# A change to a kernel

A Trainium2 kernel in raw Bass. Each change is traced through the code before it is run; then its result is given, and at the end why.

## The inputs

From the reference program:

~~~python
kernel_name = 'mk_perceiver_d1_seqx_r2_0cf77b'
~~~

The reference program's inputs, by name, type and shape:

~~~text
x: float32 [64, 32, 512]
ctx_1024: float32 [64, 257, 512]
L0_xattn_Wq: float32 [512, 512]
L0_xattn_Wk: float32 [512, 512]
L0_xattn_Wv: float32 [512, 512]
L0_xattn_Wo: float32 [512, 512]
L0_attn_Wq: float32 [2048, 512]
L0_attn_Wk: float32 [2048, 512]
L0_attn_Wv: float32 [2048, 512]
L0_attn_Wo: float32 [512, 2048]
L0_attn_lambda_q1: float32 [8, 128]
L0_attn_lambda_k1: float32 [8, 128]
L0_attn_lambda_q2: float32 [8, 128]
L0_attn_lambda_k2: float32 [8, 128]
L0_attn_rms_scale: float32 [256]
L0_ffn_gate_w: float32 [2, 512]
L0_ffn_w1: float32 [2, 512, 2048]
L0_ffn_b1: float32 [2, 2048]
L0_ffn_w2: float32 [2, 2048, 512]
L0_ffn_b2: float32 [2, 512]
L0_ffn_sw1: float32 [512, 2048]
L0_ffn_sb1: float32 [2048]
L0_ffn_sw2: float32 [2048, 512]
L0_ffn_sb2: float32 [512]
~~~

## The kernel

This version passes the check below. Parts that the changes do not touch are left out, as marked.

~~~python
from contextlib import ExitStack
import math
import concourse.bass as bass
from concourse import mybir
ALU = mybir.AluOpType
ACT = mybir.ActivationFunctionType
AX = mybir.AxisListType
F32 = mybir.dt.float32
F32R = mybir.dt.float32r
BF16 = mybir.dt.bfloat16
U32 = mybir.dt.uint32
P = 128
# ... lines 13 to 21 left out
GROUPS = TOKENS // GROUP
GT = GROUP // P
# ... lines 24 to 36 left out
CHUNKS_PER_EXPERT = HIDDEN // HC
# ... lines 38 to 593 left out
def block_c(nc, sb, pb, sem, io, x, ident, xt_hi, xt_lo):
# ... lines 595 to 725 left out
    def stages(eng, stage):
# ... lines 727 to 731 left out
        for g in range(1, GROUPS):
            stage(HEADS - 1, g, final=True)
    with nc.Block() as block:
# ... lines 735 to 745 left out
        def _(gp):
# ... lines 747 to 749 left out
            def stage(h, g, first=False, final=False):
# ... lines 751 to 753 left out
                if g == GROUPS - 1 and not final:
# ... lines 755 to 759 left out
        def _(act):
# ... lines 761 to 793 left out
            def stage(h, g, first=False, final=False):
# ... lines 795 to 805 left out
                if g == GROUPS - 1 and not final:
# ... lines 807 to 813 left out
                if g == GROUPS - 1 and not final:
# ... lines 815 to 821 left out
        def _(pe):
# ... lines 823 to 885 left out
            def stage(h, g, first=False, final=False):
# ... lines 887 to 911 left out
        def _(dve):
# ... lines 913 to 956 left out
            def stage(h, g, first=False, final=False):
# ... lines 958 to 1034 left out
def rotated(eng, outer, inner, stage):
# ... lines 1036 to 1041 left out
    for b in range(1, inner):
        stage(outer - 1, b, final=True)
def shared_ffn(nc, sb, pb, sem, name, x, xt_hi, xt_lo, b1_all, weights, io, k0, chunk0, chunks, extra):
# ... lines 1045 to 1050 left out
    o_added = sem(name + "_o_added")
    O_CREDIT = 2
    last = k0 > 0
    def beside(engine, eng, point, plain=True):
        if plain and engine in extra:
            extra[engine](eng, point, o_added, O_CREDIT)
    with nc.Block() as block:
# ... lines 1058 to 1068 left out
        def _(gp):
            def stage(c, g, first=False, final=False):
                for m in range(HT):
                    hid.pool_lo(gp, c * GROUPS + g, m, g % 2)
                beside("gpsimd", gp, g, first or final)
# ... lines 1074 to 1077 left out
        def _(act):
            def stage(c, g, first=False, final=False):
# ... lines 1080 to 1084 left out
                if g == GROUPS - 1 and not (final and last):
                    w1.split_hi(act, c + k0 + 1, shared=k0 > 0)
                beside("scalar", act, g, first or final)
# ... lines 1088 to 1091 left out
        def _(pe):
            def output(c, n, g):
# ... lines 1094 to 1096 left out
                for s in range(GT):
                    pe.wait_ge(o_added, GT * n + s + 1)
                    three_pass(pe, out_ps[s % 2][:, :], hid.terms(g % 2, s, w2)).then_inc(o_done, 1)
            def stage(c, g, first=False, final=False):
# ... lines 1101 to 1106 left out
                beside("tensor", pe, g, first or final)
# ... lines 1108 to 1113 left out
        def _(dve):
            def add(n, g):
                for s in range(GT):
                    dve.wait_ge(o_done, GT * n + s + 1)
                    dve.tensor_tensor(x[:, g * GT + s, :], out_ps[s % 2][:, :], x[:, g * GT + s, :], ALU.add).then_inc(o_added, 1)
                    beside("vector", dve, "step", chunks == 1)
            def stage(c, g, first=False, final=False):
# ... lines 1121 to 1132 left out
                if g == GROUPS - 1 and not (final and last):
# ... lines 1134 to 1136 left out
                beside("vector", dve, g, first or final)
            dve.sem_inc(o_added, O_CREDIT)
# ... lines 1139 to 1142 left out
def block_d(nc, sb, pb, sem, io, x, ident, xt_hi, xt_lo):
# ... lines 1144 to 1266 left out
    with ExitStack() as part:
# ... lines 1268 to 1296 left out
        def sync_beside(sp, point, o_added, credit):
            if point == "start":
# ... lines 1299 to 1307 left out
        def pool_beside(gp, point, o_added, credit):
            def load(g):
                gp.dma_start(rows_now[:, :, :], rows_v[:, g * GT:(g + 1) * GT, :]).then_inc(dispatch_loaded, 16)
            if point == "start":
                gp.memset(ones[:, :], 1.0).then_inc(slot_consts_loaded, 16)
                load(0)
            if point == 0:
# ... lines 1315 to 1317 left out
            if point in range(GROUPS):
                gp.wait_ge(dispatch_loaded, 16 * (point + 1))
                for s in range(GT):
                    t = point * GT + s
                    gp.indirect_dma_start(io["xn_slots"], bass.IndirectOffsetOnAxis(slots[:, t:t + 1], 0), rows_now[:, s, :], None)\
                        .then_inc(scattered, 16)
                if point + 1 < GROUPS:
                    gp.wait_ge(scattered, 16 * GT * (point + 1))
                    load(point + 1)
# ... lines 1327 to 1330 left out
            if point == "end":
                gp.wait_ge(w1.lo_ready, 2)
                w1.gather(gp, io["w1"], w_index[:, 0, 1:2])
        def scalar_beside(act, point, o_added, credit):
            if point == "start":
                act.wait_ge(score_step, 2)
                act.activation(gate_all[:, :, :], gate_all[:, :, :], ACT.Exp).then_inc(gate_exp, 1)
            if point == "end":
                act.wait_ge(idle_done, 2)
                act.activation(idle[1][:, :], idle_ps[1][:, :], ACT.Copy).then_inc(idle_read, 1)
        def tensor_beside(pe, point, o_added, credit):
            if point == 0:
# ... lines 1343 to 1346 left out
            if point == "end":
# ... lines 1348 to 1350 left out
        def vector_beside(dve, point, o_added, credit):
# ... lines 1352 to 1367 left out
            if point == "step":
                idle_sum(next(idle_tiles))
            own_step, own_base = own_start, 0
            if point == "start":
# ... lines 1372 to 1388 left out
            if point == 0:
# ... lines 1390 to 1400 left out
                chained(dve.tensor_copy(slots[:, :], slot_f[:, :]))
                dve.tensor_copy(free_slots[:, :], free_f[:, :])
                chained(dve.tensor_scalar(w_index_f[:, :, :], is_second[:, :, 0:1].broadcast_to([P, SLOT_GROUPS, CHUNKS_PER_EXPERT]),
                                          float(CHUNKS_PER_EXPERT * P), None, ALU.mult))
                chained(dve.tensor_tensor(w_index_f[:, :, :], w_index_f[:, :, :],
                                          w_base.unsqueeze(1).broadcast_to([P, SLOT_GROUPS, CHUNKS_PER_EXPERT]), ALU.add))
                dve.tensor_copy(w_index[:, :, :], w_index_f[:, :, :]).then_inc(slots_ready, 1)
                for g in range(SLOT_GROUPS):
                    ins = dve.tensor_scalar(b1_slots[:, g, :, :], b1_all[:, 0:CHUNKS_PER_EXPERT, :], is_second[:, g, 1:2],
                                            None, ALU.mult)
                chained(ins)
                for g in range(SLOT_GROUPS):
                    ins = dve.scalar_tensor_tensor(b1_slots[:, g, :, :], b1_all[:, CHUNKS_PER_EXPERT:2 * CHUNKS_PER_EXPERT, :],
                                                   is_second[:, g, 0:1], b1_slots[:, g, :, :], ALU.mult, ALU.add)
                chained(ins)
        own_start, own_slots = sem("own_start"), sem("own_slots")
        extra = {"sync": sync_beside, "gpsimd": pool_beside, "scalar": scalar_beside, "tensor": tensor_beside,
                 "vector": vector_beside}
        shared_ffn(nc, psb, ppb, sem, "s0", x, xt_hi, xt_lo, b1_all, weights, io, 0, SHARED0, 1, extra)
    with ExitStack() as part:
        def psb(name, shape, dt=F32):
            return part.enter_context(nc.sbuf_tensor(name, shape, dt))
        def ppb(name, shape, dt=F32):
            return part.enter_context(nc.psum_tensor(name, shape, dt))
        hid = Hidden("r", psb, ppb, sem)
        C = CHUNKS_PER_EXPERT
        STAGES = SLOT_GROUPS * C
        xs = psb("xs_hi", [P, KT, GROUP], F32R), psb("xs_lo", [P, KT, GROUP], F32R)
        b1_now = [psb(f"r_b1_now{i}", [P, HT]) for i in range(2)]
        index_now = [psb(f"index_now{i}", [P, 1], U32) for i in range(2)]
        expert_now = psb("expert_now", [P, 2])
        turned = ppb("r_turned", [P, KT, P])
        out_ps = [ppb(f"r_out_ps{i}", [P, D]) for i in range(GT)]
        turn_done = sem("r_turn_done")
        xs_hi_ready = sem("xs_hi_ready")
        xs_lo_ready = sem("xs_lo_ready")
        b1_ready = sem("r_b1_ready")
        index_ready = [sem(f"index_ready{i}") for i in range(2)]
        o_done = sem("r_o_done")
        o_read = sem("r_o_read")
        READ_CREDIT = GT
        idle_chain = sem("idle_chain")
        out_stored = sem("out_stored")
        gather_turn = sem("gather_turn")
        last_but_one = sem("last_but_one")
        with nc.Block() as block:
            @block.sync
            def _(sp):
                def store(g):
                    sp.wait_ge(idle_chain, g * 2 + 2)
                    sp.dma_start(out_slots_v[:, bass.ds(g * GT, GT), :], rows_now[:, :, :]).then_inc(out_stored, 16)
                def load(g):
                    sp.dma_start(rows_now[:, :, :], slots_v[:, bass.ds(g * GT, GT), :]).then_inc(rows_loaded, 16)
                sp.wait_ge(turn_done, GT)
                load(1)
                with sp.Fori(0, SLOT_GROUPS - 2) as g:
                    store(g)
                    sp.wait_ge(out_stored, g * 16 + 16)
                    load(g + 2)
                store(SLOT_GROUPS - 2)
                sp.wait_ge(w1.lo_ready, STAGES + 1)
                w1.load(sp, io["w1"], SHARED0 + 1)
                sp.wait_ge(w2.lo_ready, STAGES + 1)
                w2.load(sp, io["w2"], SHARED0 + 1)
                store(SLOT_GROUPS - 1)
                sp.wait_ge(out_stored, 16 * SLOT_GROUPS)
            @block.gpsimd
            def _(gp):
                def stage(g, c, first=False, final=False):
                    n = g * C + c
                    for m in range(HT):
                        hid.pool_lo(gp, n, m, c % 2)
                        if m == 1:
                            gp.wait_ge(index_ready[1], n + 1)
                            gp.sem_inc(gather_turn, 1)
                            w2.gather(gp, io["w2"], index_now[1][:, :])
                    if not (final and c >= C - 2):
                        gp.wait_ge(index_ready[0], n + 1)
                        gp.sem_inc(gather_turn, 1)
                        w1.gather(gp, io["w1"], index_now[0][:, :])
# ... lines 1481 to 1488 stand in the diff
                    n = g * C + c
                    for m in range(HT):
# ... lines 1491 to 1500 stand in the diff
            @block.tensor
            def _(pe):
                def turn(g, s, first=False):
                    if not first or s:
                        pe.wait_ge(xs_lo_ready, g * GT + s)
                    for k in range(KT):
                        mm = pe.transpose(turned[:, k, :], rows_now[:, s, k * P:(k + 1) * P], ident[:, :])
                    mm.then_inc(turn_done, 1)
                def output(n, g, c, turning=False, mark=False):
                    pe.wait_ge(w2.lo_ready, n + 2)
                    pe.wait_ge(hid.lo_ready, HT * n + HT)
                    if turning:
                        pe.wait_ge(rows_loaded, 16 * (g + 2))
                    for s in range(GT):
                        if turning:
                            turn(g + 1, s)
                        if c == 0:
                            pe.wait_ge(o_read, GT * g + s + 1)
                        mm = three_pass(pe, out_ps[s][:, :], hid.terms(c % 2, s, w2), start=c == 0, stop=c == C - 1)
                        if c == C - 1:
                            mm.then_inc(o_done, 1)
                    if mark:
                        mm.then_inc(last_but_one, 1)
                def stage(g, c, first=False, final=False):
                    n = g * C + c
                    pe.wait_ge(w1.lo_ready, n + 2)
                    if c == 0:
                        pe.wait_ge(xs_lo_ready, g * GT + GT)
                    for m in range(HT):
                        hid.product(pe, n, m, w1, lambda k: (xs[0][:, k, :], xs[1][:, k, :]), first)
                    if not first:
                        output(n - 1, g if c else g - 1, (c - 1) % C, turning=c == C - 1 and not final,
                               mark=c == C - 1 and final)
                pe.wait_ge(rows_loaded, 16)
                for s in range(GT):
                    turn(0, s, first=True)
                rotated(pe, SLOT_GROUPS, C, stage)
# ... lines 1538 to 1545 stand in the diff
                def biases(n, g, c):
                    dve.tensor_scalar(b1_now[c % 2][:, :], b1_slots[:, bass.ds(g, 1), c, :].rearrange("p a n -> p (a n)"), 1.0, None, ALU.mult)\
                        .then_inc(b1_ready, 1)
                def index(i, g, c):
                    dve.tensor_scalar(index_now[i][:, :], w_index[:, bass.ds(g, 1), c], 1.0, None, ALU.mult).then_inc(index_ready[i], 1)
                def evacuate(g):
                    dve.tensor_copy(expert_now[:, :], is_second[:, bass.ds(g, 1), :].rearrange("p a n -> p (a n)"))\
                        .then_inc(idle_chain, 1)
                    dve.wait_ge(idle_chain, g * 2 + 1)
                    for s in range(GT):
                        dve.wait_ge(o_done, g * GT + s + 1)
                        dve.scalar_tensor_tensor(rows_now[:, s, :], idle[1][:, :], expert_now[:, 1:2], out_ps[s][:, :],
                                                 ALU.mult, ALU.add).then_inc(o_read, 1)
                    dve.wait_ge(o_read, g * GT + GT + READ_CREDIT)
                    for s in range(GT):
                        ins = dve.scalar_tensor_tensor(rows_now[:, s, :], idle[0][:, :], expert_now[:, 0:1], rows_now[:, s, :],
                                                       ALU.mult, ALU.add)
                    ins.then_inc(idle_chain, 1)
                def stage(g, c, first=False, final=False):
                    n = g * C + c
                    dve.wait_ge(b1_ready, n + 1)
                    for m in range(HT):
                        hid.vector_relu(dve, n, m, b1_now[c % 2], first)
                        if m == 1:
                            if not first:
# ... lines 1571 to 1589 stand in the diff
                evacuate(SLOT_GROUPS - 1)
    routed_in = [rows_now, sb("routed_in", [P, GT, D])]
    fetched = [sem(f"fetched{i}") for i in range(2)]
    routed_added = sem("routed_added")
    stored = sem("stored")
    out_v = io["out"].rearrange("(t p) d -> p t d", p=P)
    rest = CHUNKS_PER_EXPERT - 1
    def sync_last(sp, point, o_added, credit):
        if point == "start":
            return
        for g in range(GROUPS):
            sp.wait_ge(routed_added, GT * (g + 1))
            sp.wait_ge(o_added, GT * (GROUPS * (rest - 1) + g + 1) + credit)
            sp.dma_start(out_v[:, g * GT:(g + 1) * GT, :], x[:, g * GT:(g + 1) * GT, :]).then_inc(stored, 16)
        sp.wait_ge(stored, 16 * GROUPS)
    def pool_last(gp, point, o_added, credit):
        groups = {"start": (0, 1), 1: (2,), 2: (3,)}.get(point, ())
        for g in groups:
            if g >= 2:
                gp.wait_ge(routed_added, GT * (g - 1))
            for s in range(GT):
                t = g * GT + s
# ... lines 1612 to 1618 stand in the diff
                    dve.wait_ge(fetched[g % 2], 16 * GT * (g // 2 + 1))
                rows = x[:, g * GT + s, :]
                dve.tensor_tensor(rows, routed_in[g % 2][:, s, :], rows, ALU.add).then_inc(routed_added, 1)
    shared_ffn(nc, sb, pb, sem, "s1", x, xt_hi, xt_lo, b1_all, weights, io, 1 + STAGES, SHARED0 + 1, rest,
               {"sync": sync_last, "gpsimd": pool_last, "vector": vector_last})
def slot_constants():
    import numpy as np
    p = np.arange(P)[:, None]
    token = np.arange(TILES)[None, :] * P + p
    least = np.broadcast_to(TOKENS - GROUP * np.arange(SLOT_GROUPS)[None, :], (P, SLOT_GROUPS))
    rows = np.arange(CHUNKS_PER_EXPERT)[None, :] * P + p
    return np.concatenate([token, SLOTS - 1 - token, least, rows], 1).astype(np.float32)
def build(nc, io):
    with ExitStack() as ctx:
        def sem(name):
            return ctx.enter_context(nc.semaphore(name))
        def cross_sem(name):
            cross_sems.append(nc.alloc_semaphore(name))
            return cross_sems[-1]
        cross_sems = []
        def scope():
            stack = ctx.enter_context(ExitStack())
            def sb(name, shape, dt=F32):
                return stack.enter_context(nc.sbuf_tensor(name, shape, dt))
            def pb(name, shape, dt=F32):
                return stack.enter_context(nc.psum_tensor(name, shape, dt))
            return stack, sb, pb
        _, sb, pb = scope()
        x = sb("x_res", [P, TILES, D])
        ident = sb("ident", [P, P])
        const_loaded = cross_sem("const_loaded")
        cross, csb, cpb = scope()
        cos_k, sin_k = csb("cos_k", [P, TK]), csb("sin_k", [P, TK])
        key_last, value_last = csb("key_last", [P, KT, BATCH]), csb("value_last", [P, KT, BATCH])
        ctx_raw = [csb(f"ctx_raw{i}", [P, KT, 2 * TKM]) for i in range(2)]
        ctx_loaded = [cross_sem(f"ctx_loaded{i}") for i in range(2)]
        weights = [(csb(n + "_hi", [P, KT, D], F32R), csb(n + "_lo", [P, KT, D], F32R)) for n in ("wk", "wv", "wo")]
        with nc.Block() as block:
            @block.sync
            def _(sp):
                sp.dma_start(ident[:, :], io["ident"]).then_inc(const_loaded, 16)
                sp.dma_start(cos_k[:, :], io["cos"]).then_inc(const_loaded, 16)
                sp.dma_start(sin_k[:, :], io["sin"]).then_inc(const_loaded, 16)
        stack, asb, apb = scope()
        block_a(nc, asb, apb, cross_sem, io, x, ident, cos_k, sin_k, key_last, value_last, weights, const_loaded,
                ctx_raw, ctx_loaded)
        stack.close()
        stack, bsb, bpb = scope()
        block_b(nc, bsb, bpb, cross_sem, io, x, ident, cos_k, sin_k, key_last, value_last, weights, ctx_raw, ctx_loaded)
        stack.close()
        cross.close()
        nc.clear_and_free_semaphores(cross_sems)
        nc.all_engine_barrier()
        _, sb, pb = scope()
        xt_hi, xt_lo = sb("x_t_hi", [P, KT, TOKENS], F32R), sb("x_t_lo", [P, KT, TOKENS], F32R)
        stack, csb, cpb = scope()
        block_c(nc, csb, cpb, sem, io, x, ident, xt_hi, xt_lo)
        stack.close()
        stack, dsb, dpb = scope()
        block_d(nc, dsb, dpb, sem, io, x, ident, xt_hi, xt_lo)
        stack.close()
def kernel(**inputs):
    import ml_dtypes
    import numpy as np
    import concourse.bacc as bacc
    from concourse.bass_utils import run_bass_kernel_spmd
    a = {n: np.asarray(v) for n, v in inputs.items()}
    half = X_HEAD // 2
    inv_freq = (1.0 / np.float32(10000.0) ** (np.arange(0, X_HEAD, 2, dtype=np.float32) / np.float32(X_HEAD))).astype(np.float32)
    angle = np.outer(np.arange(TK, dtype=np.float32), inv_freq).astype(np.float32).T
    cos, sin = np.cos(angle), np.sin(angle)
    wq, wk, wv = (a[f"L0_attn_{n}"].reshape(HEADS, 2, DH, KT, P) for n in ("Wq", "Wk", "Wv"))
    w_qk = np.concatenate([wq, wk], 1).transpose(0, 4, 3, 1, 2).reshape(HEADS, P, KT, 4 * DH)
    w_v = wv.transpose(0, 4, 3, 1, 2).reshape(HEADS, P, KT, 2 * DH)
    w_o = a["L0_attn_Wo"].reshape(D, HEADS, 2, DH).transpose(1, 3, 2, 0)
    w1 = np.concatenate([a["L0_ffn_w1"], a["L0_ffn_sw1"][None]]).reshape(EXPERTS, KT, P, CHUNKS_PER_EXPERT, HC)
    w2 = np.concatenate([a["L0_ffn_w2"], a["L0_ffn_sw2"][None]]).reshape(CHUNKS, HT, P, D)
    b1 = np.concatenate([a["L0_ffn_b1"], a["L0_ffn_sb1"][None]]).reshape(CHUNKS, HT, P)
    b2 = np.concatenate([a["L0_ffn_b2"], a["L0_ffn_sb2"][None]])
    same = np.arange(4)[:, None] == np.arange(P)[None, :] // TQ
    arrays = {
        "x": a["x"].reshape(TOKENS, D),
        "ctx_main": a["ctx_1024"][:, :TKM].reshape(BATCH * TKM, D).T,
        "ctx_last": a["ctx_1024"][:, TKM].T,
        "Wq": a["L0_xattn_Wq"].T, "Wk": a["L0_xattn_Wk"].T, "Wv": a["L0_xattn_Wv"].T, "Wo": a["L0_xattn_Wo"].T,
        "ident": np.eye(P, dtype=np.float32),
# ... lines 1705 to 1733 left out
~~~

## The check

Each version is built for the chip and then run in the instruction-level simulator with its race detector on. The run must end, and the outputs must be finite and agree with the reference within bounds. A version can fail by a data race, a semaphore race, a deadlock, NaN or inf, wrong values, a read of memory that it has not written, or a refusal by the build. The simulator fills memory that was never written with NaN and refuses most reads of bytes that still belong to an earlier tile.

## Change 1, to the kernel above

~~~diff
--- before.py
+++ after.py
@@ -1481,8 +1481,8 @@
                 rotated(gp, SLOT_GROUPS, C, stage)
             @block.scalar
             def _(act):
-                def slots_hi(g):
-                    for s in range(GT):
+                def slots_hi(g, tiles):
+                    for s in tiles:
                         act.wait_ge(turn_done, g * GT + s + 1)
                         act.activation(xs[0][:, :, s * P:(s + 1) * P], turned[:, :, :], ACT.Copy).then_inc(xs_hi_ready, 1)
                 def stage(g, c, first=False, final=False):
@@ -1491,10 +1491,13 @@
                         hid.scalar_hi(act, n, m, c % 2)
                         if m == 0 and not first:
                             w2.split_hi(act, n, shared=False)
+                    turning = c == C - 1 and not final
+                    if turning:
+                        slots_hi(g + 1, [0])
                     w1.split_hi(act, n + 2, shared=final and c == C - 1)
-                    if c == C - 1 and not final:
-                        slots_hi(g + 1)
-                slots_hi(0)
+                    if turning:
+                        slots_hi(g + 1, range(1, GT))
+                slots_hi(0, range(GT))
                 rotated(act, SLOT_GROUPS, C, stage)
                 act.wait_ge(last_but_one, 1)
                 w2.split_hi(act, STAGES, shared=False)
@@ -1538,8 +1541,8 @@
                 output(STAGES - 1, SLOT_GROUPS - 1, C - 1)
             @block.vector
             def _(dve):
-                def slots_lo(g):
-                    for s in range(GT):
+                def slots_lo(g, tiles):
+                    for s in tiles:
                         dve.wait_ge(xs_hi_ready, g * GT + s + 1)
                         dve.tensor_tensor(xs[1][:, :, s * P:(s + 1) * P], turned[:, :, :],
                                           f32(xs[0][:, :, s * P:(s + 1) * P]), ALU.subtract).then_inc(xs_lo_ready, 1)
@@ -1571,19 +1574,22 @@
                                 w2.split_lo(dve, n)
                                 dve.wait_ge(w2.lo_ready, n + 1)
                             index(1, g, c)
+                    turning = c == C - 1 and not final
+                    if turning:
+                        slots_lo(g + 1, [0])
                     w1.split_lo(dve, n + 2)
                     dve.wait_ge(w1.lo_ready, n + 3)
                     if not (final and c >= C - 2):
                         index(0, g + (c + 2) // C, (c + 2) % C)
                     if not (final and c == C - 1):
                         biases(n + 1, g + (c + 1) // C, (c + 1) % C)
-                    if c == C - 1 and not final:
-                        slots_lo(g + 1)
+                    if turning:
+                        slots_lo(g + 1, range(1, GT))
                     if c == 0 and not first:
                         evacuate(g - 1)
                 dve.sem_inc(o_read, READ_CREDIT)
                 biases(0, 0, 0)
-                slots_lo(0)
+                slots_lo(0, range(GT))
                 rotated(dve, SLOT_GROUPS, C, stage)
                 w2.split_lo(dve, STAGES)
                 dve.wait_ge(out_stored, 16 * (SLOT_GROUPS - 1))
@@ -1612,7 +1618,7 @@
                 gp.indirect_dma_start(routed_in[g % 2][:, s, :], None, io["out_slots"], bass.IndirectOffsetOnAxis(slots[:, t:t + 1], 0))\
                     .then_inc(fetched[g % 2], 16)
     def vector_last(dve, point, o_added, credit):
-        groups = {0: (0, 1), 1: (2,), 2: (3,)}.get(point, ())
+        groups = {1: (0, 1), 2: (2,), 3: (3,)}.get(point, ())
         for g in groups:
             for s in range(GT):
                 if s == 0:
~~~

### Trace

1. Diff order.
 - Hunk 1: `slots_hi` takes a tile list. It reads PSUM `turned`, writes `xs[0]`, waits `turn_done`, and increments `xs_hi_ready`.
 - Hunk 2: in a turning stage, tile 0 moves ahead of `w1.split_hi(act, n + 2)` and tiles 1..GT-1 stay behind it.
 - Hunk 3: `slots_lo` takes the same list. It reads `turned` and `xs[0]`, writes `xs[1]`, and increments `xs_lo_ready`.
 - Hunk 4: tile 0 moves ahead of `w1.split_lo(dve, n + 2)`, `index(0, ...)` and `biases`.
 - Hunk 5: `vector_last` moves the routed additions into `x` from points 0, 1, 2 to points 1, 2, 3.

2. Counts of hunks 1 and 3. At the start `range(GT)` gives the old sequence, with waits 1..GT. In a turning stage the list [0] followed by 1..GT-1 waits for (g+1)*GT+1, then +2 and so on. Each semaphore still receives GT increments per group, in order. `turning` is false at the last group's last chunk, as before. With g a loop register, `g + 1` was already used in the same way.

3. Can ACT's early wait block for ever? Take g=0, c=C-1, n=C-1. The wait is `turn_done` >= GT+1. PE issues that transpose in `output(n - 1, ..., turning=...)`, after all products of stage n.
 - The products need `w1.lo_ready` >= n+2, which DVE's stage n-1 supplies through `split_lo(dve, n + 1)`.
 - `output` needs `w2.lo_ready` >= n+1. That comes from `w2.split_lo(dve, n)` inside DVE's m loop, ahead of the moved slice.
 - `hid.lo_ready` >= HT*n comes from the pool's stage n-1, whose index waits need only DVE stages n-1 and n-2.
 - `rows_loaded` >= 16*(g+2) is 32 here, from `load(1)` after the first GT transposes.

 For a middle g, `load(g + 1)` follows `store(g - 1)`, which follows `evacuate(g - 1)` in DVE stage (g, 0). That stage is earlier, since c == 0 precedes C-1. Nothing on this path needs `w1` chunk n+2, so no cycle forms.

4. Is the shared `turned` buffer still safe? PE's `turn(g + 1, 1)` waits `xs_lo_ready` >= (g+1)*GT+1, which DVE now raises earlier. DVE's own read follows `xs_hi_ready`, so ACT's and DVE's reads of that bank are serial, and both precede the next transpose. The later tiles behave as before.

5. Does writing `xs` tile 0 earlier hit the products of stage n? The products stand before the transposes on PE, and the Trainium skill's TensorE page says matmuls complete in program order. `turn_done` therefore proves those reads are over. The wait inside the loop closes this.

6. Neighbours in hunks 2 and 4. `w1.split_hi` still follows every `hid.scalar_hi` of the stage, and the split bodies are left out. `index(0, ...)` keeps its place behind `dve.wait_ge(w1.lo_ready, n + 3)`. `slots_lo` on tile 0 touches none of `w1`, `index_now` or `b1_now`. No new same-engine pair arises here.

7. Hunk 5: which points exist? `beside("vector", dve, g, first or final)` fires only in the first stage and the final ones. The visible end of `rotated` runs `stage(outer - 1, b, final=True)` for b=1..inner-1. Group 3 in the tables implies GROUPS is 4. So point 0 is stage (0, 0), and points 1, 2, 3 are the last chunk's groups 1, 2, 3. All three new keys are reached once.

8. Does the pool hang on the later additions? The start fetches groups 0 and 1.
 - At point 1 the pool waits `routed_added` >= GT, which DVE gives at its own point 1 after its stage's work. The pool has already finished `pool_lo` of that stage.
 - At point 2 it waits for 2*GT, also given at point 1.
 - DVE's point 2 waits for the group 2 fetch, and point 3 for the group 3 fetch, each issued one pool point earlier.

 The `fetched` counts stay 16*GT and 32*GT. The sync queue still waits for both `routed_added` and `o_added`, so stores come after both additions. No deadlock closes, and no addition is lost from the counts.

9. What does DVE do just before each new point? `add(n, g)` performs `x[:, g*GT+s, :] += out_ps[s % 2]`. The body of the stage is left out, but the pipeline lags by one: `hid` terms alternate by g % 2, and lines follow the credit to finish the last output. So stage (last, b) adds output group b-1, and `beside` is the last line of `stage`.
 - Point 1: just added group 0; routed now adds groups 0 and 1.
 - Point 2: just added group 1; routed adds group 2.
 - Point 3: just added group 2; routed adds group 3.

 Only point 1 overlaps. Under the old table point 1 took group 2 and point 2 took group 3, away from the just-written group.

10. Is group 0 at point 1 ordered by any wait? The writer is `dve.tensor_tensor(x[:, g * GT + s, :], ...).then_inc(o_added, 1)`. The reader is `dve.tensor_tensor(rows, routed_in[g % 2][:, s, :], rows, ALU.add)`, with `rows` the same slice of `x`. The printed wait between them is on `fetched[0]` >= 16*GT, met by DMAs issued at the start of the block, so it says nothing about DVE's additions. DVE has no visible wait on `o_added`.

11. Might `o_done` supply the order indirectly? PE waits `o_added` >= GT*n+s+1, with a credit of 2. For s=GT-1 this proves real additions only up to count GT*n+GT-2. The group's last two additions, s=GT-2 and s=GT-1, have no later PE answer for DVE to wait on. Any relu of this same stage after them would wait on products that PE issues before this output, so that gives no proof either. The routed additions of tiles GT-2 and GT-1 then read and write rows whose previous write nothing orders.

12. Is queue order enough on this engine? The skill's VectorE page says DRAIN does not make a same-engine read-after-write safe and that the compiler treats it as needing a semaphore. It also reports that one intervening DVE op removes the stale read in measurement. With GT greater than 1 there are GT-1 such additions between the pair, so values may well be right, but that is distance, not a wait. The kernel itself waits in such cases: `dve.wait_ge(o_read, g * GT + GT + READ_CREDIT)` stands before `rows_now` is re-read on DVE, although GT writes separate each pair there too.

13. What of the reverse pair, a routed addition followed by an output addition? Group 1 is routed at point 1 and output-added in stage (last, 2). That addition's `o_done` follows PE products, which depend on DVE's later relus, so it is ordered transitively. Groups 2 and 3 have the same shape. They close.

14. Weighing. The slice moves in hunks 1 to 4 close. The move of group 0 to point 1 leaves two DVE read-modify-writes of the same `x` rows without a semaphore between them, on every schedule. No hang or count error precedes it. The hidden stage body is the remaining doubt, since a wait on `o_added` there would close the pair. The forecast is a data race on `x` in the last shared block.

Verdict before the run: it fails with a data race (chance of passing: 23 in 100).

### Result

The version failed with a data race.

~~~text
RaceCondition: Single-core race (core 0)
READ(x_res) without proper synchronization with prior op WRITE(x_res) which is DVE instruction #2910, but this READ is only synchronized with DVE instructions through #2909.
Prior Instruction I-9612 : DVE TensorTensor wait:S[s1_o_done]>=35 out=[dt.float32@x_res_set+1024:[[8192, 128], [1, 512]]] in=[dt.float32@s1_out_ps0_set:[[512, 128], [1, 512]], dt.float32@x_res_set+1024:[[8192, 128], [1, 512]]] op=AluOpType.add  update:S[s1_o_added]++1
Current Instruction I-9618 : DVE TensorTensor out=[dt.float32@x_res_set+1024:[[8192, 128], [1, 512]]] in=[dt.float32@rows_now_set+1024:[[2048, 128], [1, 512]], dt.float32@x_res_set+1024:[[8192, 128], [1, 512]]] op=AluOpType.add  update:S[routed_added]++1
~~~

## Why change 1 failed

Another version passed the same check. Against the failing version:

~~~diff
--- before.py
+++ after.py
@@ -1619,12 +1619,15 @@
                     .then_inc(fetched[g % 2], 16)
     def vector_last(dve, point, o_added, credit):
         groups = {1: (0, 1), 2: (2,), 3: (3,)}.get(point, ())
+        if groups:
+            dve.wait_ge(o_added, GT * (GROUPS * (rest - 1) + point) + credit)
         for g in groups:
             for s in range(GT):
                 if s == 0:
                     dve.wait_ge(fetched[g % 2], 16 * GT * (g // 2 + 1))
                 rows = x[:, g * GT + s, :]
                 dve.tensor_tensor(rows, routed_in[g % 2][:, s, :], rows, ALU.add).then_inc(routed_added, 1)
+            dve.wait_ge(routed_added, GT * (g + 1))
     shared_ffn(nc, sb, pb, sem, "s1", x, xt_hi, xt_lo, b1_all, weights, io, 1 + STAGES, SHARED0 + 1, rest,
                {"sync": sync_last, "gpsimd": pool_last, "vector": vector_last})
 def slot_constants():
~~~

`groups = {1: (0, 1), 2: (2,), 3: (3,)}` routes group 0 at point 1, right after that group's last output additions. The message gives a row of 8192 = 16 tiles of 512; offset 1024 is tile 2. With four groups, GT = 4. `s1_o_done>=35` is GT·8 + 2 + 1, so n = 8, s = 2, and `rest` = 3.

For s = 3, PE waits `o_added` >= 36. Two are credit, so 34 additions are proven, ending with tile 1. DVE learns this through `o_done`. Additions 35 and 36 (tiles 2 and 3) stay unproven; the routed read of tile 2 meets #2910 with proof only through #2909.

In the passing kernel, groups 0 and 1 were routed at point 0, before this block's output additions; for groups 2 and 3, routed at points 1 and 2, later `o_done` waits covered their earlier output additions.

The repair's first wait at point 1 is 4·(4·2 + 1) + 2 = 38: 36 additions plus credit. That is a real cure. The deciding rule, from message and skill, is that DVE queue order does not make a read-after-write safe. The skill also measures that one intervening DVE op removes the stale read, and three additions intervene here, so a chip likely escapes; not run.

On a chip. Only the checker objects to this; by the code and the pages no harm to the result on a chip follows (not run).

The trace in hindsight. Steps 9 to 11 decided it, and the message confirms the 34-addition bound.

Step 13 is false for group 3: "Groups 2 and 3 have the same shape. They close." Group 3 is routed at point 3, the last stage, so no later relu exists. By the lag of step 9, PE's waits for n = 11 begin at 45, or 43 real additions, all before that routing. Tiles 12 and 13 are likely unordered against their final output additions. The repair's `dve.wait_ge(routed_added, GT * (g + 1))` orders them, so the passing version lacks this fault; the failing run stopped earlier and does not show it. For group 1, step 13 rested on left-out relu and product code.

Step 12 also miscounts `evacuate`: GT-1 writes, not GT, separate each write of a `rows_now` tile from its re-read. The comparison holds, since that is the same distance as here.

Step 9 rested on the left-out stage body; the message settles the lag and the missing wait for group 0.

To carry over. When an in-place update moves next to another update of the same rows on VectorE, subtract the credit from the waits and see which last tiles stay unproven. Check both directions, including the last group, which no later stage follows.
